# A change to a kernel

A Trainium2 kernel in Tile. Each change is traced through the code before it is run; then its result is given, and at the end why.

## The inputs

From the reference program:

~~~python
kernel_name = 'mk_perceiver_d2_seqx_r4_3895b4'
~~~

The reference program's inputs, by name, type and shape:

~~~text
x: float32 [64, 32, 256]
ctx_1024: float32 [64, 257, 256]
mask_SxS2_ik1: int32 [32, 257]
L0_xattn_Wq: float32 [256, 256]
L0_xattn_bq: float32 [256]
L0_xattn_Wk: float32 [256, 256]
L0_xattn_bk: float32 [256]
L0_xattn_Wv: float32 [256, 256]
L0_xattn_bv: float32 [256]
L0_attn_ln1_g: float32 [256]
L0_attn_ln1_b: float32 [256]
L0_attn_ln2_g: float32 [256]
L0_attn_ln2_b: float32 [256]
L0_attn_time_decay: float32 [256]
L0_attn_time_first: float32 [256]
L0_attn_tm_k: float32 [1, 1, 256]
L0_attn_tm_v: float32 [1, 1, 256]
L0_attn_tm_r: float32 [1, 1, 256]
L0_attn_Wk: float32 [256, 256]
L0_attn_Wv: float32 [256, 256]
L0_attn_Wr: float32 [256, 256]
L0_attn_Wo: float32 [256, 256]
L0_attn_cm_k: float32 [1, 1, 256]
L0_attn_cm_r: float32 [1, 1, 256]
L0_attn_Wck: float32 [1024, 256]
L0_attn_Wcr: float32 [256, 256]
L0_attn_Wcv: float32 [256, 1024]
L0_ffn_Wg: float32 [256, 8]
L0_ffn_We: float32 [8, 256, 256]
L0_ffn_be: float32 [8, 256]
L1_xattn_wq: float32 [256, 256]
L1_xattn_wk: float32 [128, 256]
L1_xattn_wv: float32 [128, 256]
L1_xattn_wo: float32 [256, 256]
L1_xattn_ln_gamma: float32 [256]
L1_xattn_ln_beta: float32 [256]
L1_attn_in_proj_w: float32 [1024, 256]
L1_attn_in_proj_b: float32 [1024]
L1_attn_conv_w: float32 [512, 1, 4]
L1_attn_conv_b: float32 [512]
L1_attn_x_proj_w: float32 [33, 512]
L1_attn_x_proj_b: float32 [33]
L1_attn_A_log: float32 [512, 16]
L1_attn_D: float32 [512]
L1_attn_out_proj_w: float32 [256, 512]
L1_attn_out_proj_b: float32 [256]
L1_attn_ln_gamma: float32 [256]
L1_attn_ln_beta: float32 [256]
L1_ffn_gate_w: float32 [8, 256]
L1_ffn_gate_b: float32 [8]
L1_ffn_rms_w: float32 [8]
L1_ffn_w1: float32 [8, 256, 512]
L1_ffn_b1: float32 [8, 512]
L1_ffn_w2: float32 [8, 512, 256]
L1_ffn_b2: float32 [8, 256]
~~~

## The kernel

This version passes the check below. Parts that the changes do not touch are left out, as marked.

~~~python
from contextlib import ExitStack
import concourse.bass as bass
import concourse.tile as tile
from concourse import mybir
from concourse.masks import make_identity
from concourse._compat import with_exitstack
F32 = mybir.dt.float32
BF16 = mybir.dt.bfloat16
I32 = mybir.dt.int32
AF = mybir.ActivationFunctionType
ALU = mybir.AluOpType
AX = mybir.AxisListType
P = 128
NB, T, S, D = 64, 32, 257, 256
NTOK = NB * T
NT = NTOK // P
NBLK = 4
BT = NTOK // NBLK
NEG = -1.0e9
BIG = -1.0e38
MAGIC = 12582912.0
LN_EPS = 1e-5
RMS_EPS = 1e-6
F32_EPS = 1.1920928955078125e-07
_CHAN = [
# ... lines 26 to 38 left out
NCHAN = _n
class Ctx:
    pass
def _consts(k):
    nc, c = k.nc, k.const
    k.ident = c.tile([P, P], F32, name="ident", tag="ident")
    make_identity(nc, k.ident)
    k.identb = c.tile([P, P], BF16, name="identb", tag="identb")
    nc.vector.tensor_copy(k.identb, k.ident)
    k.ones = c.tile([P, P], F32, name="ones", tag="ones")
    nc.gpsimd.memset(k.ones, 1.0)
    k.eps = {}
    for j, e in enumerate((LN_EPS, RMS_EPS, F32_EPS)):
        k.eps[e] = c.tile([P, 1], F32, name=f"eps{j}", tag=f"eps{j}")
        nc.gpsimd.memset(k.eps[e], e)
    k.bmask = c.tile([P, 4], F32, name="bmask", tag="bmask")
    nc.vector.tensor_reduce(k.bmask, k.ident.rearrange("p (j n) -> p j n", n=32), AX.X, ALU.add)
    k.chan = c.tile([P, NCHAN], F32, name="chan", tag="chan")
    nc.scalar.dma_start(k.chan, k.i["chan"])
def _chan(k, name, j=0):
    at = CHAN_AT[name] + j
    return k.chan[:, at : at + 1]
def _rsqrt(k, out, in_, scale, eps):
    n = in_.shape[0]
    k.nc.scalar.activation(out, in_, AF.Sqrt, bias=k.eps[eps][:n], scale=scale)
    k.nc.vector.reciprocal(out, out)
def _stats(k, tiles, tag):
    nc = k.nc
    mv = k.small.tile([P, 4, 2], F32, name="mv", tag=f"mv{tag}")
    for j, t in enumerate(tiles):
        st = k.small.tile([P, 6], F32, name="st", tag="st")
        nc.vector.bn_stats(st, t)
        nc.vector.bn_aggr(mv[:, j, :], st)
    rstd = k.small.tile([P, 4], F32, name="rstd", tag=f"rstd{tag}")
    _rsqrt(k, rstd, mv[:, :, 1], 1.0, LN_EPS)
    return mv, rstd
def _norm(k, out, x, mv, rstd, j):
    k.nc.vector.tensor_scalar(out, x, mv[:, j, 0:1], rstd[:, j : j + 1], ALU.subtract, ALU.mult)
def _to_channels(k, tiles, evac):
    for c in range(2):
        ps = k.psa.tile([P, BT], F32, name="tps", tag="a")
        for j, t in enumerate(tiles):
            k.nc.tensor.transpose(ps[:, j * P : (j + 1) * P], t[:, c * P : (c + 1) * P], k.ident)
        evac(c, ps)
def _load_w(k, pool, name, nk, n, eng=None):
    t = pool.tile([P, nk, n], F32, name=f"w_{name}", tag=f"w_{name}")
    (eng or k.nc.sync).dma_start(t, k.i[name].rearrange("(k p) n -> p k n", p=P))
    return t
def stage0(k):
    nc, i = k.nc, k.i
    with ExitStack() as es:
        w = es.enter_context(k.tc.tile_pool(name="w0", bufs=1))
        blk = es.enter_context(k.tc.tile_pool(name="blk0", bufs=2))
        ld = es.enter_context(k.tc.tile_pool(name="ld0", bufs=2))
        wk = es.enter_context(k.tc.tile_pool(name="wk0", bufs=2))
# ... lines 94 to 96 left out
        bv = w.tile([1, D], F32, name="bv", tag="bv")
        nc.scalar.dma_start(bv, i["L0_xattn_bv"])
        mask = w.tile([P, S], I32, name="mask", tag="mask")
        for j in range(4):
            nc.scalar.dma_start(mask[32 * j : 32 * j + 32, :], i["mask_SxS2_ik1"])
        off = w.tile([P, S], I32, name="off", tag="off")
        nc.vector.tensor_scalar(off, mask, 0.0, None, ALU.is_equal)
        neg = w.tile([P, S], F32, name="neg", tag="neg")
        nc.gpsimd.memset(neg, NEG)
        for b in range(NBLK):
# ... lines 107 to 109 left out
            for j in range(4):
                t = wk.tile([P, D], F32, name="xn", tag="xn", bufs=4)
                _norm(k, t, xs[j], mv, rstd, j)
                xn.append(t)
            xnT = blk.tile([P, 2, BT], F32, name="xnT", tag="xnT", bufs=1)
            _to_channels(k, xn, lambda c, ps: nc.scalar.copy(xnT[:, c, :], ps))
            qT = blk.tile([P, 2, BT], F32, name="qT", tag="qT", bufs=1)
            for o in range(2):
                ps = k.psa.tile([P, BT], F32, name="qps", tag="a")
# ... lines 119 to 121 left out
            qk = blk.tile([P, 2, BT], F32, name="qk", tag="qk")
            for d in range(2):
                ps = k.psa.tile([P, BT], F32, name="qkps", tag="a")
# ... lines 125 to 127 left out
            qb = k.small.tile([P, 4], F32, name="qb", tag="qb")
            ps = k.psb.tile([P, 4], F32, name="qbps", tag="b")
# ... lines 130 to 136 left out
            for j in range(4):
                g = 4 * b + j
                cT = ld.tile([P, 4, 2, S], F32, name="cT", tag="cT")
                nc.sync.dma_start(cT, i["ctxT"][g])
                cn = ld.tile([P, 4, 2, D], F32, name="cn", tag="cn")
                for e in range(4):
                    nc.sync.dma_start(cn[:, e], i["ctx"][4 * g + e, 0 : 2 * P, :].rearrange("(m p) d -> p m d", p=P))
                cl = ld.tile([4, D], F32, name="cl", tag="cl")
                nc.sync.dma_start(cl, i["ctx"][4 * g : 4 * g + 4, 2 * P, :])
                _quant_ctx(k, cn.rearrange("p e m d -> p (e m) d"), 8, P, k.cq[:, 8 * g : 8 * g + 8, :], k.cdq[:, 8 * g : 8 * g + 8], wk)
                sc = k.psa.tile([P, S], F32, name="sc", tag="a")
# ... lines 148 to 154 left out
                s = wk.tile([P, S], F32, name="s", tag="s")
                nc.vector.tensor_scalar(s, sc, qb[:, j : j + 1], None, ALU.add)
                nc.vector.copy_predicated(s, off, neg)
                nm = k.small.tile([P, 1], F32, name="nm", tag="nm")
                nc.vector.tensor_reduce(nm, s, AX.X, ALU.max, negate=True)
                sm = k.small.tile([P, 1], F32, name="sm", tag="sm")
                p = wk.tile([P, S], F32, name="p", tag="p")
                nc.scalar.activation(p, s, AF.Exp, bias=nm, accum_out=sm)
                rs = k.small.tile([P, 1], F32, name="rs", tag="rs")
                nc.vector.reciprocal(rs, sm)
                pl = k.small.tile([P, 4], F32, name="pl", tag="pl")
                nc.vector.tensor_scalar(pl, k.bmask, p[:, 2 * P : 2 * P + 1], None, ALU.mult)
                pt_ps = k.psb.tile([P, 3, P], F32, name="pt_ps", tag="b")
# ... lines 168 to 170 left out
                pt = wk.tile([P, 3, P], F32, name="pt", tag="pt")
                nc.scalar.copy(pt[:, 0:2, :], pt_ps[:, 0:2, :])
                nc.scalar.copy(pt[0:4, 2, :], pt_ps[0:4, 2, :])
                av_ps = k.psb.tile([P, D], F32, name="av_ps", tag="b")
# ... lines 175 to 179 left out
                av = wk.tile([P, D], F32, name="av", tag="av")
                nc.scalar.activation(av, av_ps, AF.Copy, scale=rs)
                avT_ps = k.psb.tile([P, 2, P], F32, name="avT_ps", tag="b")
                for c in range(2):
                    nc.tensor.transpose(avT_ps[:, c, :], av[:, c * P : (c + 1) * P], k.ident)
                avT = wk.tile([P, 2, P], F32, name="avT", tag="avT")
                nc.scalar.copy(avT, avT_ps)
                o_ps = k.psb.tile([P, D], F32, name="o_ps", tag="b")
# ... lines 188 to 191 left out
def _quant_ctx(k, src, nt, n, ints, dq, pool):
    nc = k.nc
    ss = k.small.tile([P, 8], F32, name="ss", tag="q_ss")
    for t in range(nt):
        junk = pool.tile([P, D], F32, name="junk", tag="junk", bufs=1)
        nc.scalar.activation(junk[:n], src[:, t, :], AF.Square, accum_out=ss[:n, t : t + 1])
    rr = k.small.tile([P, 8], F32, name="rr", tag="q_rr")
    _rsqrt(k, rr[:n, :nt], ss[:n, :nt], 1.0 / D, RMS_EPS)
    _quant_tail(k, src, nt, n, rr, ints, dq, pool)
def _quant_tail(k, src, nt, n, rr, ints, dq, pool):
    nc = k.nc
    am = k.small.tile([P, 8], F32, name="am", tag="q_am")
# ... lines 204 to 207 left out
    sc = k.small.tile([P, 8], F32, name="qsc", tag="q_sc")
# ... lines 209 to 211 left out
    r = pool.tile([P, nt, D], F32, name="r", tag="q_r", bufs=1)
# ... lines 213 to 215 left out
def _shift_mix(k, pool, hT, names):
    nc = k.nc
    d = pool.tile([P, 2, 16, T], F32, name="d", tag="u")
# ... lines 219 to 225 left out
    for n in names:
        o = pool.tile([P, 2, 16, T], F32, name="mix", tag="u")
# ... lines 228 to 231 left out
def stage1(k):
    nc, i = k.nc, k.i
    with ExitStack() as es:
        w = es.enter_context(k.tc.tile_pool(name="w1", bufs=1))
        u = es.enter_context(k.tc.tile_pool(name="u1", bufs=9))
        wk = es.enter_context(k.tc.tile_pool(name="wk1", bufs=1))
# ... lines 238 to 240 left out
        wdec = w.tile([P, 2], F32, name="wdec", tag="wdec")
# ... lines 242 to 244 left out
        wt = w.tile([P, 2, 16, T + 1], F32, name="wt", tag="wt")
# ... lines 246 to 248 left out
        def padded(name, fill):
            t = w.tile([P, 2, 16, T + 1], F32, name=name, tag=name)
            nc.gpsimd.memset(t, fill)
            return t
        hT, kp = padded("hT", 0.0), padded("kp", BIG)
        e1b, e2b, e2bv, vp = (padded(n, 0.0) for n in ("e1b", "e2b", "e2bv", "vp"))
        def seq(t):
            return t.rearrange("p c b t -> p (c b t)")
        def cur(t):
            return t[:, :, :, 1:].rearrange("p c b t -> p (c b) t")
        def prev(t):
            return t[:, :, :, 0:T].rearrange("p c b t -> p (c b) t")
        def flat(t):
            return t.rearrange("p c b t -> p (c b) t")
        def new(name="u"):
            return u.tile([P, 2, 16, T], F32, name=name, tag="u")
        def new_p(name):
            return u.tile([P, 2, 16, T + 1], F32, name=name, tag="u")
        def project(wname, xT, evac):
            for o in range(2):
                ps = k.psa.tile([P, BT], F32, name="prj", tag="a")
                for c in range(2):
                    nc.tensor.matmul(ps, wT[wname][:, c, o * P : (o + 1) * P], xT[:, c, :], start=c == 0, stop=c == 1)
                evac(o, ps)
        def norm_to(xs, scales, g, b):
            def evac(c, ps):
                nc.scalar.activation(
                    hT[:, c, :, 1:], ps.rearrange("p (b t) -> p b t", t=T), AF.Identity,
                    bias=_chan(k, b, c), scale=_chan(k, g, c),
                )
            hn = []
            for j in range(4):
                t = wk.tile([P, D], F32, name="hn", tag="hn", bufs=4)
                nc.vector.tensor_scalar(t, xs[j], scales[0][:, j, 0:1], scales[1][:, j : j + 1], ALU.subtract, ALU.mult)
                hn.append(t)
            _to_channels(k, hn, evac)
        for b in range(NBLK):
# ... lines 286 to 288 left out
            for j in range(4):
                t = wk.tile([P, D], F32, name="xn", tag="xn", bufs=6)
                _norm(k, t, xs[j], mv, rstd, j)
                xn.append(t)
            r2 = k.small.tile([P, 4], F32, name="r2", tag="r2")
            nc.vector.tensor_tensor(r2, rstd, rstd, ALU.mult)
# ... lines 295 to 299 left out
            def seqs(ps):
                return ps.rearrange("p (b t) -> p b t", t=T)
# ... lines 302 to 305 left out
            pp = new_p("pp")
            nc.vector.tensor_tensor_scan(seq(pp), seq(wt), seq(kp), BIG, ALU.add, ALU.max)
            t1 = new("t1")
            nc.vector.tensor_tensor(flat(t1), prev(pp), cur(wt), ALU.add)
            nc.vector.tensor_tensor(flat(t1), flat(t1), cur(pp), ALU.subtract)
            nc.scalar.activation(cur(e1b), flat(t1), AF.Exp)
            t2 = new("t2")
            nc.gpsimd.tensor_tensor(flat(t2), cur(kp), cur(pp), ALU.subtract)
            nc.scalar.activation(cur(e2b), flat(t2), AF.Exp)
            nc.gpsimd.tensor_tensor(cur(e2bv), cur(e2b), cur(vp), ALU.mult)
            aa, bb = new_p("aa"), new_p("bb")
            nc.vector.tensor_tensor_scan(seq(aa), seq(e1b), seq(e2bv), 0.0, ALU.mult, ALU.add)
            nc.vector.tensor_tensor_scan(seq(bb), seq(e1b), seq(e2b), 0.0, ALU.mult, ALU.add)
            p, e1, e2 = new("p"), new("e1"), new("e2")
            for c in range(2):
                uc = _chan(k, "L0_attn_time_first", c)
                nc.vector.scalar_tensor_tensor(p[:, c], kp[:, c, :, 1:], uc, pp[:, c, :, 0:T], ALU.add, ALU.max)
                nc.vector.scalar_tensor_tensor(e2[:, c], kp[:, c, :, 1:], uc, p[:, c], ALU.add, ALU.subtract)
            nc.gpsimd.tensor_tensor(flat(e1), prev(pp), flat(p), ALU.subtract)
            nc.scalar.activation(e2, e2, AF.Exp)
            nc.scalar.activation(e1, e1, AF.Exp)
            num, den = new("num"), new("den")
            nc.vector.tensor_tensor(flat(den), flat(e1), prev(bb), ALU.mult)
            nc.vector.tensor_tensor(flat(den), flat(den), flat(e2), ALU.add)
            nc.vector.reciprocal(flat(den), flat(den))
            nc.gpsimd.tensor_tensor(flat(e2), flat(e2), cur(vp), ALU.mult)
            nc.vector.tensor_tensor(flat(num), flat(e1), prev(aa), ALU.mult)
            nc.vector.tensor_tensor(flat(num), flat(num), flat(e2), ALU.add)
            nc.gpsimd.tensor_tensor(flat(sr), flat(sr), flat(den), ALU.mult)
            nc.vector.tensor_tensor(flat(num), flat(num), flat(sr), ALU.mult)
            rw = num.rearrange("p c b t -> p c (b t)")
            for j in range(4):
                ps = k.psb.tile([P, D], F32, name="wo", tag="b")
                for c in range(2):
                    nc.tensor.matmul(ps, rw[:, c, j * P : (j + 1) * P], wT["o"][:, c, :], start=c == 0, stop=c == 1)
                nc.vector.tensor_tensor(xn[j], ps, xn[j], ALU.add)
                nc.gpsimd.tensor_tensor(xs[j], xs[j], xn[j], ALU.add)
            mv2, rstd2 = _stats(k, xn, "1b")
            norm_to(xn, (mv2, rstd2), "L0_attn_ln2_g", "L0_attn_ln2_b")
            xk, xr = _shift_mix(k, u, hT, ["L0_attn_cm_k", "L0_attn_cm_r"])
            kk = wk.tile([P, 8, BT], F32, name="kk", tag="kk")
            for h in range(8):
                ps = k.psa.tile([P, BT], F32, name="ck", tag="a")
                for c in range(2):
                    nc.tensor.matmul(ps, wck[:, c, h * P : (h + 1) * P], xk[:, c, :], start=c == 0, stop=c == 1)
                nc.scalar.activation(kk[:, h, :], ps, AF.Relu)
                nc.gpsimd.tensor_tensor(kk[:, h, :], kk[:, h, :], kk[:, h, :], ALU.mult)
            for j in range(4):
                r = slice(j * P, (j + 1) * P)
                ps = k.psb.tile([P, D], F32, name="cr", tag="b")
                for c in range(2):
                    nc.tensor.matmul(ps, xr[:, c, r], wT["cr"][:, c, :], start=c == 0, stop=c == 1)
                sg = wk.tile([P, D], F32, name="sg", tag="sg", bufs=2)
                nc.scalar.activation(sg, ps, AF.Sigmoid)
                ps2 = k.psb.tile([P, D], F32, name="cv", tag="b")
                for h in range(8):
                    nc.tensor.matmul(ps2, kk[:, h, r], wcv[:, h, :], start=h == 0, stop=h == 7)
                nc.vector.tensor_tensor(sg, ps2, sg, ALU.mult)
                nc.gpsimd.tensor_tensor(xs[j], xs[j], sg, ALU.add)
def stage2(k):
    nc, i = k.nc, k.i
    E = 8
    with ExitStack() as es:
        w = es.enter_context(k.tc.tile_pool(name="w2", bufs=1))
        wk = es.enter_context(k.tc.tile_pool(name="wk2", bufs=2))
        wg = _load_w(k, w, "L0_ffn_Wg", 2, E)
        we = w.tile([P, 2, E, D], F32, name="we", tag="we")
        for c in range(2):
            nc.sync.dma_start(we[:, c], i["L0_ffn_We"][:, c * P : (c + 1) * P, :].rearrange("e p d -> p e d"))
        be = w.tile([E, D], F32, name="be", tag="be")
        nc.scalar.dma_start(be, i["L0_ffn_be"])
        before = w.tile([P, E, E], F32, name="before", tag="before")
        nc.gpsimd.memset(before, 0.0)
        for e in range(1, E):
            nc.gpsimd.memset(before[:, e, 0:e], 1.0)
        for b in range(NBLK):
            xs = k.x[4 * b : 4 * b + 4]
            mv, rstd = _stats(k, xs, "2")
            xn = []
            for j in range(4):
                t = wk.tile([P, D], F32, name="xn", tag="xn", bufs=8)
                _norm(k, t, xs[j], mv, rstd, j)
                xn.append(t)
            xT = wk.tile([P, 2, BT], F32, name="xT", tag="xT")
            _to_channels(k, xn, lambda c, ps: nc.scalar.copy(xT[:, c, :], ps))
            lg = k.psb.tile([P, 4, E], F32, name="lg", tag="b")
# ... lines 392 to 394 left out
            def rows(name):
                return k.small.tile([P, 4], F32, name=name, tag=name)
            def over(t):
                return t.unsqueeze(2).to_broadcast([P, 4, E])
            mx, sm = rows("mx"), rows("sm")
            pr = wk.tile([P, 4, E], F32, name="pr", tag="pr")
            nc.vector.tensor_reduce(mx, lg, AX.X, ALU.max)
            nc.vector.tensor_tensor(pr, lg, over(mx), ALU.subtract)
            nc.scalar.activation(pr, pr, AF.Exp)
            nc.vector.tensor_reduce(sm, pr, AX.X, ALU.add)
            nc.vector.reciprocal(sm, sm)
            nc.vector.tensor_tensor(pr, pr, over(sm), ALU.mult)
            mine = pr.unsqueeze(3).to_broadcast([P, 4, E, E])
            other = pr.unsqueeze(2).to_broadcast([P, 4, E, E])
            gt = wk.tile([P, 4, E, E], F32, name="gt", tag="gt")
            eq = wk.tile([P, 4, E, E], F32, name="eq", tag="eq")
            nc.vector.tensor_tensor(gt, other, mine, ALU.is_gt)
            nc.vector.tensor_tensor(eq, other, mine, ALU.is_equal)
            nc.vector.tensor_tensor(eq, eq, before.unsqueeze(1).to_broadcast([P, 4, E, E]), ALU.mult)
            nc.vector.tensor_tensor(gt, gt, eq, ALU.add)
            rank = wk.tile([P, 4, E], F32, name="rank", tag="rank")
            nc.vector.tensor_reduce(rank, gt, AX.X, ALU.add)
            nc.vector.tensor_scalar(rank, rank, 2.0, None, ALU.is_lt)
            nc.vector.tensor_tensor(pr, pr, rank, ALU.mult)
            nc.vector.tensor_reduce(sm, pr, AX.X, ALU.add)
            nc.vector.reciprocal(sm, sm)
            nc.vector.tensor_tensor(pr, pr, over(sm), ALU.mult)
            gT_ps = k.psb.tile([P, BT], F32, name="gT_ps", tag="b")
            for j in range(4):
                nc.tensor.transpose(gT_ps[0:E, j * P : (j + 1) * P], pr[:, j, :], k.ident)
            gT = wk.tile([E, BT], F32, name="gT", tag="gT")
            nc.scalar.copy(gT, gT_ps[0:E, :])
            for j in range(4):
                r = slice(j * P, (j + 1) * P)
                ps = k.psb.tile([P, D], F32, name="beps", tag="b")
                nc.tensor.matmul(ps, gT[:, r], be, start=True, stop=True)
                nc.vector.tensor_tensor(xs[j], ps, xs[j], ALU.add)
                for e in range(0, E, 2):
                    ps = k.psa.tile([P, 2, D], F32, name="weps", tag="a")
# ... lines 434 to 439 left out
def _weights_quant(k, w, wk):
# ... lines 441 to 443 left out
    for n in ("L1_xattn_wqT", "L1_xattn_wkvT", "L1_xattn_woT"):
        raw[n] = wk.tile([P, 2, D], F32, name=f"raw_{n}", tag="raw", bufs=3)
        nc.sync.dma_start(raw[n], i[n].rearrange("(k p) n -> p k n", p=P))
    sums = wk.tile([P, 4], F32, name="wsums", tag="wsums")
    for j, (_, n, lo, hi) in enumerate(parts):
        nc.vector.tensor_reduce(sums[:, j : j + 1], raw[n][:, :, lo:hi], AX.XY, ALU.add, apply_absolute_value=True)
    tot = k.psb.tile([P, 4], F32, name="wtot", tag="b")
    nc.tensor.matmul(tot, k.ones, sums, start=True, stop=True)
    mw = w.tile([P, 4], F32, name="mw", tag="mw")
    for j, (_, n, lo, hi) in enumerate(parts):
        nc.vector.tensor_scalar(mw[:, j : j + 1], tot[:, j : j + 1], 1.0 / ((hi - lo) * D), 1e-5, ALU.mult, ALU.max)
    sc = wk.tile([P, 4], F32, name="wsc", tag="wsc")
    nc.vector.reciprocal(sc, mw)
    wb = {n: w.tile([P, 2, D], BF16, name=f"b_{n}", tag=f"b_{n}") for n in raw}
    for j, (_, n, lo, hi) in enumerate(parts):
        r = wk.tile([P, 2, D], F32, name="wr", tag="wr")[:, :, 0 : hi - lo]
        nc.vector.tensor_scalar(r, raw[n][:, :, lo:hi], sc[:, j : j + 1], MAGIC, ALU.mult, ALU.add)
        nc.vector.tensor_scalar(r, r, MAGIC, 1.0, ALU.subtract, ALU.min)
        nc.vector.tensor_scalar(wb[n][:, :, lo:hi], r, -1.0, None, ALU.max)
    return wb["L1_xattn_wqT"], wb["L1_xattn_wkvT"], wb["L1_xattn_woT"], mw
def stage3(k):
    nc, i = k.nc, k.i
    with ExitStack() as es:
        w = es.enter_context(k.tc.tile_pool(name="w3", bufs=1))
        wk = es.enter_context(k.tc.tile_pool(name="wk3", bufs=2))
        wq, wkv, wo, mw = _weights_quant(k, w, wk)
        gamma = w.tile([P, D], F32, name="gamma", tag="gamma")
        beta = w.tile([P, D], F32, name="beta", tag="beta")
        nc.scalar.dma_start(gamma, i["L1_xattn_ln_gamma"].partition_broadcast(P))
        nc.scalar.dma_start(beta, i["L1_xattn_ln_beta"].partition_broadcast(P))
        half = w.tile([P, 2], F32, name="half", tag="half")
        nc.vector.tensor_reduce(half, k.ident.rearrange("p (i l d) -> p l i d", l=2, d=16), AX.XY, ALU.add)
        diag = w.tile([4, 4, 32], F32, name="diag", tag="diag")
        nc.vector.tensor_copy(diag, k.ident[0:4, 0:4].unsqueeze(2).to_broadcast([4, 4, 32]))
        pick = w.tile([NB, NB, 4], F32, name="pick", tag="pick")
        nc.vector.tensor_copy(pick, k.ident[0:NB, 0:NB].unsqueeze(2).to_broadcast([NB, NB, 4]))
        qsc = w.tile([P, 1], F32, name="qsc", tag="qsc")
        nc.vector.tensor_tensor(qsc, mw[:, 0:1], mw[:, 1:2], ALU.mult)
        nc.vector.tensor_scalar(qsc, qsc, 0.25, None, ALU.mult)
        last = w.tile([NB, 1, D], F32, name="last", tag="last")
        nc.sync.dma_start(last[:, 0, :], i["ctx"][:, 2 * P, :])
        lq = w.tile([NB, 1, D], BF16, name="lq", tag="lq")
        ldq = w.tile([NB, 1], F32, name="ldq", tag="ldq")
        _quant_ctx(k, last, 1, NB, lq, ldq, wk)
        lqT_ps = k.psb.tile([P, 2, NB], BF16, name="lqT_ps", tag="b")
        for c in range(2):
            nc.tensor.transpose(lqT_ps[:, c, :], lq[:, 0, c * P : (c + 1) * P], k.identb[0:NB, 0:NB])
        lqT = w.tile([P, 2, NB], BF16, name="lqT", tag="lqT")
        nc.scalar.copy(lqT, lqT_ps)
        lkv_ps = k.psb.tile([NB, D], F32, name="lkv_ps", tag="b")
        for c in range(2):
            nc.tensor.matmul(lkv_ps, lqT[:, c, :], wkv[:, c, :], start=c == 0, stop=c == 1)
        lkv = w.tile([NB, D], F32, name="lkv", tag="lkv")
        nc.vector.tensor_scalar(lkv, lkv_ps, ldq, None, ALU.mult)
        lkT_ps = k.psb.tile([P, NB], F32, name="lkT_ps", tag="b")
        nc.tensor.transpose(lkT_ps, lkv[:, 0:P], k.ident[0:NB, 0:NB])
        lkT = w.tile([P, NB], F32, name="lkT", tag="lkT")
        nc.scalar.copy(lkT, lkT_ps)
        for b in range(NBLK):
            xs = k.x[4 * b : 4 * b + 4]
            mv, rstd = _stats(k, xs, "3")
            xn = wk.tile([P, 4, D], F32, name="xn", tag="xn")
            for j in range(4):
                _norm(k, xn[:, j, :], xs[j], mv, rstd, j)
            rr = k.small.tile([P, 8], F32, name="rr", tag="q_rr")
# ... lines 509 to 511 left out
            xq = wk.tile([P, 4, D], BF16, name="xq", tag="xq")
            dq = k.small.tile([P, 4], F32, name="dq", tag="dq")
            _quant_tail(k, xn, 4, P, rr, xq, dq, wk)
            nc.vector.tensor_scalar(dq, dq, qsc, None, ALU.mult)
            o4 = wk.tile([P, 4, 4, 2, 2, 16], F32, name="o4", tag="o4")
            for j in range(4):
                g = 4 * b + j
                xqT_ps = k.psb.tile([P, 2, P], BF16, name="xqT_ps", tag="b")
                for c in range(2):
                    nc.tensor.transpose(xqT_ps[:, c, :], xq[:, j, c * P : (c + 1) * P], k.identb)
                xqT = wk.tile([P, 2, P], BF16, name="xqT", tag="xqT")
                nc.scalar.copy(xqT, xqT_ps)
                q_ps = k.psb.tile([P, D], F32, name="q_ps", tag="b")
                for c in range(2):
                    nc.tensor.matmul(q_ps, xqT[:, c, :], wq[:, c, :], start=c == 0, stop=c == 1)
                q = wk.tile([P, D], F32, name="q", tag="q")
                nc.vector.tensor_scalar(q, q_ps, dq[:, j : j + 1], None, ALU.mult)
                qT_ps = k.psb.tile([P, 2, 4, T], F32, name="qT_ps", tag="b")
                for h in range(2):
                    nc.tensor.transpose(qT_ps[:, h].rearrange("p e n -> p (e n)"), q[:, h * P : (h + 1) * P], k.ident)
                qm = wk.tile([P, 4, 2, 2, T], F32, name="qm", tag="qm")
                for l in range(2):
                    nc.vector.tensor_scalar(
                        qm[:, :, l].rearrange("p e g n -> p g e n"), qT_ps, half[:, l : l + 1], None, ALU.mult
                    )
                kT = wk.tile([P, 4, S], F32, name="kT", tag="kT")
                kv = wk.tile([P, 4, 2, D], F32, name="kv", tag="kv")
                for e in range(4):
                    cqT_ps = k.psb.tile([P, 2, 2, P], BF16, name="cqT_ps", tag="b")
# ... lines 541 to 543 left out
                    cqT = wk.tile([P, 2, 2, P], BF16, name="cqT", tag="cqT")
                    nc.scalar.copy(cqT, cqT_ps)
                    for m in range(2):
                        kv_ps = k.psb.tile([P, D], F32, name="kv_ps", tag="b")
                        for c in range(2):
                            nc.tensor.matmul(kv_ps, cqT[:, c, m, :], wkv[:, c, :], start=c == 0, stop=c == 1)
                        at = 8 * g + 2 * e + m
                        nc.scalar.activation(kv[:, e, m, :], kv_ps, AF.Copy, scale=k.cdq[:, at : at + 1])
                    kT_ps = k.psb.tile([P, 2, P], F32, name="kT_ps", tag="b")
                    for m in range(2):
                        nc.tensor.transpose(kT_ps[:, m, :], kv[:, e, m, 0:P], k.ident)
                    nc.vector.tensor_copy(kT[:, e, 0 : 2 * P], kT_ps.rearrange("p m n -> p (m n)"))
                nc.gpsimd.tensor_copy(kT[:, :, 2 * P], lkT[:, 4 * g : 4 * g + 4])
                vl_ps = k.psb.tile([4, 4, P], F32, name="vl_ps", tag="b")
                for e in range(4):
                    nc.tensor.matmul(vl_ps[:, e, :], pick[:, 4 * g + e, :], lkv[:, P : 2 * P], start=True, stop=True)
                vl = wk.tile([4, 4, P], F32, name="vl", tag="vl")
                nc.vector.tensor_tensor(
                    vl, vl_ps, diag.rearrange("i j c -> i (j c)").unsqueeze(1).to_broadcast([4, 4, P]), ALU.mult
                )
                for e in range(4):
                    p = wk.tile([P, 4, S], F32, name="p", tag="p")
                    nm = k.small.tile([P, 4], F32, name="nm", tag="nm3")
                    sm = k.small.tile([P, 4], F32, name="sm", tag="sm3")
                    for h in range(4):
                        r = slice(32 * h, 32 * h + 32)
                        sc = k.psa.tile([P, S], F32, name="sc", tag="a")
                        nc.tensor.matmul(sc, qm[r, e].rearrange("p l g n -> p (l g n)"), kT[r, e, :], start=True, stop=True)
                        nc.vector.tensor_reduce(nm[:, h : h + 1], sc, AX.X, ALU.max, negate=True)
                        nc.scalar.activation(p[:, h, :], sc, AF.Exp, bias=nm[:, h : h + 1], accum_out=sm[:, h : h + 1])
                    rs = k.small.tile([P, 4], F32, name="rs", tag="rs3")
                    nc.vector.reciprocal(rs, sm)
                    nc.vector.tensor_scalar(rs, rs, mw[:, 2:3], None, ALU.mult)
                    pt = wk.tile([P, 2, 4, P], F32, name="pt", tag="pt")
                    for m in range(2):
                        pt_ps = k.psa.tile([P, 4, P], F32, name="pt_ps", tag="a")
# ... lines 580 to 582 left out
                    pl_ps = k.psb.tile([4, P], F32, name="pl_ps", tag="b")
                    nc.tensor.transpose(pl_ps, p[:, :, 2 * P], k.ident)
                    pl = wk.tile([4, P], F32, name="pl", tag="pl")
                    nc.scalar.copy(pl, pl_ps)
                    o_ps = k.psb.tile([P, 4, 2, 16], F32, name="o_ps", tag="b")
# ... lines 588 to 596 left out
                    for l in range(2):
                        for gg in range(2):
                            r = slice(32 * (2 * l + gg), 32 * (2 * l + gg) + 32)
                            nc.vector.tensor_tensor(
                                o4[32 * e : 32 * e + 32, j, :, l, gg, :], o_ps[r, :, l, :],
                                rs[r, :].unsqueeze(2).to_broadcast([32, 4, 16]), ALU.mult,
                            )
            ot = [o4[:, j].rearrange("p i l g d -> p (i l g d)") for j in range(4)]
            mv, rstd = _stats(k, ot, "3b")
            y = wk.tile([P, 4, D], F32, name="y", tag="xn")
            for j in range(4):
                _norm(k, y[:, j, :], ot[j], mv, rstd, j)
            nc.gpsimd.tensor_tensor(y, y, gamma.unsqueeze(1).to_broadcast([P, 4, D]), ALU.mult)
            nc.gpsimd.tensor_tensor(y, y, beta.unsqueeze(1).to_broadcast([P, 4, D]), ALU.add)
            yq = wk.tile([P, 4, D], BF16, name="yq", tag="xq")
            dy = k.small.tile([P, 4], F32, name="dy", tag="dq")
            _quant_ctx(k, y, 4, P, yq, dy, wk)
            nc.vector.tensor_scalar(dy, dy, mw[:, 3:4], None, ALU.mult)
            for j in range(4):
                yqT_ps = k.psb.tile([P, 2, P], BF16, name="yqT_ps", tag="b")
                for c in range(2):
                    nc.tensor.transpose(yqT_ps[:, c, :], yq[:, j, c * P : (c + 1) * P], k.identb)
                yqT = wk.tile([P, 2, P], BF16, name="yqT", tag="xqT")
                nc.scalar.copy(yqT, yqT_ps)
                ps = k.psb.tile([P, D], F32, name="wo_ps", tag="b")
# ... lines 622 to 624 left out
def stage4(k):
    nc, i = k.nc, k.i
    N, C = 16, 4
    with ExitStack() as es:
        w = es.enter_context(k.tc.tile_pool(name="w4", bufs=1))
        wk = es.enter_context(k.tc.tile_pool(name="wk4", bufs=2))
        dram = es.enter_context(k.tc.tile_pool(name="dram4", bufs=2, space=bass.MemoryType.DRAM))
        win = _load_w(k, w, "L1_attn_in_projT", 2, 4 * D)
        wx = _load_w(k, w, "L1_attn_x_projT", C, 2 * N + 1)
        wout = _load_w(k, w, "L1_attn_out_projT", C, D)
        bx = w.tile([2 * N + 1, 1], F32, name="bx", tag="bx")
        nc.scalar.dma_start(bx, i["L1_attn_x_proj_b"])
        bout = w.tile([1, D], F32, name="bout", tag="bout")
        nc.scalar.dma_start(bout, i["L1_attn_out_proj_b"])
        gamma = w.tile([P, D], F32, name="gamma", tag="gamma")
        beta = w.tile([P, D], F32, name="beta", tag="beta")
        nc.scalar.dma_start(gamma, i["L1_attn_ln_gamma"].partition_broadcast(P))
        nc.scalar.dma_start(beta, i["L1_attn_ln_beta"].partition_broadcast(P))
        A = w.tile([P, C, N], F32, name="A", tag="A")
        nc.scalar.dma_start(A, i["L1_attn_A_log"].rearrange("(c p) n -> p c n", p=P))
        nc.scalar.activation(A, A, AF.Exp)
        nc.vector.tensor_scalar(A, A, -1.0, None, ALU.mult)
        dA = []
        for n in range(2):
            t = w.tile([P, C, 16, T], F32, name=f"dA{n}", tag=f"dA{n}")
            nc.gpsimd.memset(t[:, :, :, 0:1], 0.0)
            dA.append(t)
        xpad = w.tile([P, C, 16, T + 3], F32, name="xpad", tag="xpad")
        nc.gpsimd.memset(xpad[:, :, :, 0:3], 0.0)
        for b in range(NBLK):
            xs = k.x[4 * b : 4 * b + 4]
            mv, rstd = _stats(k, xs, "4")
            xn = []
            for j in range(4):
                t = wk.tile([P, D], F32, name="xn", tag="xn", bufs=6)
                _norm(k, t, xs[j], mv, rstd, j)
                xn.append(t)
            xT = wk.tile([P, 2, BT], F32, name="xT", tag="xT", bufs=1)
            _to_channels(k, xn, lambda c, ps: nc.scalar.copy(xT[:, c, :], ps))
            zs = wk.tile([P, C, BT], F32, name="zs", tag="zs", bufs=1)
            for o in range(8):
                ps = k.psa.tile([P, BT], F32, name="inps", tag="a")
                for c in range(2):
                    nc.tensor.matmul(ps, win[:, c, o * P : (o + 1) * P], xT[:, c, :], start=c == 0, stop=c == 1)
                bias = _chan(k, "L1_attn_in_proj_b", o)
                if o < C:
                    nc.scalar.activation(
                        xpad[:, o, :, 3:], ps.rearrange("p (b t) -> p b t", t=T), AF.Identity, bias=bias
                    )
                else:
                    nc.scalar.activation(zs[:, o - C, :], ps, AF.Silu, bias=bias)
            xc = wk.tile([P, C, 16, T], F32, name="xc", tag="xc")
            for c in range(C):
# ... lines 678 to 684 left out
            nc.scalar.activation(xc, xc, AF.Silu)
            xcf = xc.rearrange("p c b t -> p c (b t)")
            ssm_ps = k.psb.tile([2 * N + 1, BT], F32, name="ssm_ps", tag="b")
            for c in range(C):
                nc.tensor.matmul(ssm_ps, wx[:, c, :], xcf[:, c, :], start=c == 0, stop=c == C - 1)
            ssm = wk.tile([2 * N + 1, BT], F32, name="ssm", tag="ssm", bufs=1)
            nc.scalar.activation(ssm, ssm_ps, AF.Identity, bias=bx)
            dt = ssm[2 * N : 2 * N + 1, :]
            sp = wk.tile([2 * N + 1, 4, BT], F32, name="sp", tag="sp", bufs=1)
            e_, u_, r_, l_ = (sp[2 * N : 2 * N + 1, q, :] for q in range(4))
            nc.scalar.activation(e_, dt, AF.Abs)
            nc.scalar.activation(e_, e_, AF.Exp, scale=-1.0)
            nc.vector.tensor_scalar(u_, e_, 1.0, None, ALU.add)
            nc.scalar.activation(l_, u_, AF.Ln)
            nc.vector.reciprocal(r_, u_)
            nc.vector.scalar_tensor_tensor(e_, u_, 1.0, e_, ALU.subtract, ALU.subtract)
            nc.vector.tensor_tensor(e_, e_, r_, ALU.mult)
            nc.vector.tensor_tensor(l_, l_, e_, ALU.subtract)
            nc.vector.scalar_tensor_tensor(dt, dt, 0.0, l_, ALU.max, ALU.add)
            rows = dram.tile([2 * N + 1, BT], F32, name="rows", tag="rows")
            nc.scalar.dma_start(rows, ssm)
            dtb = wk.tile([P, BT], F32, name="dtb", tag="dtb")
            nc.sync.dma_start(dtb, rows[2 * N, :].partition_broadcast(P))
            dtx = wk.tile([P, C, BT], F32, name="dtx", tag="dtx", bufs=1)
            nc.vector.tensor_tensor(dtx, xcf, dtb.unsqueeze(1).to_broadcast([P, C, BT]), ALU.mult)
            y = wk.tile([P, C, BT], F32, name="y", tag="y")
            for c in range(C):
                nc.scalar.activation(y[:, c, :], xcf[:, c, :], AF.Copy, scale=_chan(k, "L1_attn_D", c))
            dt3 = dtb.rearrange("p (b t) -> p b t", t=T)
            bc_rows = rows[0 : 2 * N, :].rearrange("(two n) t -> n two t", two=2)
            for n in range(N):
                bc = wk.tile([P, 2, BT], F32, name="bc", tag="bc", bufs=3)
                nc.sync.dma_start(bc, bc_rows[n].partition_broadcast(P))
                da = dA[n % 2]
                for c in range(C):
                    nc.scalar.activation(da[:, c, :, 1:], dt3[:, :, 1:], AF.Exp, scale=A[:, c, n : n + 1])
                h = wk.tile([P, C, BT], F32, name="h", tag="h", bufs=3)
                nc.gpsimd.tensor_tensor(h, dtx, bc[:, 0:1, :].to_broadcast([P, C, BT]), ALU.mult)
                hf = h.rearrange("p c t -> p (c t)")
                nc.vector.tensor_tensor_scan(hf, da.rearrange("p c b t -> p (c b t)"), hf, 0.0, ALU.mult, ALU.add)
                nc.vector.tensor_tensor(h, h, bc[:, 1:2, :].to_broadcast([P, C, BT]), ALU.mult)
                nc.gpsimd.tensor_tensor(y[:, 0:2], y[:, 0:2], h[:, 0:2], ALU.add)
                nc.vector.tensor_tensor(y[:, 2:4], y[:, 2:4], h[:, 2:4], ALU.add)
            nc.vector.tensor_tensor(y, y, zs, ALU.mult)
            for j in range(4):
                ps = k.psb.tile([P, D], F32, name="outps", tag="b")
# ... lines 731 to 735 left out
            for j in range(4):
                _norm(k, xn[j], xn[j], mv, rstd, j)
                nc.gpsimd.tensor_tensor(xn[j], xn[j], gamma, ALU.mult)
                nc.gpsimd.tensor_tensor(xs[j], xs[j], beta, ALU.add)
                nc.gpsimd.tensor_tensor(xs[j], xs[j], xn[j], ALU.add)
def stage5(k, out):
    nc, i = k.nc, k.i
    E, H = 8, 32
    with ExitStack() as es:
        w = es.enter_context(k.tc.tile_pool(name="w5", bufs=1))
        wk = es.enter_context(k.tc.tile_pool(name="wk5", bufs=2))
        wg = _load_w(k, w, "L1_ffn_gate_wT", 2, E)
        bg = w.tile([1, E], F32, name="bg", tag="bg")
        nc.scalar.dma_start(bg, i["L1_ffn_gate_b"])
        rms = w.tile([P, E], F32, name="rms", tag="rms")
        nc.scalar.dma_start(rms, i["L1_ffn_rms_w"].partition_broadcast(P))
        b2 = w.tile([E, D], F32, name="b2", tag="b2")
        nc.scalar.dma_start(b2, i["L1_ffn_b2"])
        w1 = w.tile([P, 2, H, P], F32, name="w1", tag="w1")
        w2 = w.tile([P, H, D], F32, name="w2", tag="w2")
        w1d = i["L1_ffn_w1"].rearrange("e (c p) h -> c p e h", p=P)
        w2d = i["L1_ffn_w2"].rearrange("e (q p) d -> e p q d", p=P)
        for e in range(E):
            for c in range(2):
                nc.sync.dma_start(w1[:, c, 4 * e : 4 * e + 4, :].rearrange("p q h -> p (q h)"), w1d[c, :, e, :])
            nc.sync.dma_start(w2[:, 4 * e : 4 * e + 4, :], w2d[e])
        for b in range(NBLK):
            xs = k.x[4 * b : 4 * b + 4]
            mv, rstd = _stats(k, xs, "5")
            xn = []
            for j in range(4):
                t = wk.tile([P, D], F32, name="xn", tag="xn", bufs=4)
                _norm(k, t, xs[j], mv, rstd, j)
                xn.append(t)
            xT = wk.tile([P, 2, BT], F32, name="xT", tag="xT")
            _to_channels(k, xn, lambda c, ps: nc.scalar.copy(xT[:, c, :], ps))
            lg_ps = k.psa.tile([P, 4, E], F32, name="lg_ps", tag="a")
# ... lines 773 to 776 left out
            def rows(name):
                return k.small.tile([P, 4], F32, name=name, tag=name)
            def over(t):
                return t.unsqueeze(2).to_broadcast([P, 4, E])
            lg = wk.tile([P, 4, E], F32, name="lg", tag="lg")
            sq = wk.tile([P, 4, E], F32, name="sq", tag="sq")
            nc.vector.tensor_copy(lg, lg_ps)
            nc.vector.tensor_tensor(sq, lg, lg, ALU.mult)
            ms, mx, gt, gn = rows("ms"), rows("mx"), rows("gt"), rows("gn")
            nc.vector.tensor_reduce(ms, sq, AX.X, ALU.add)
            _rsqrt(k, ms, ms, 1.0 / E, F32_EPS)
            nc.vector.tensor_tensor(lg, lg, over(ms), ALU.mult)
            nc.vector.tensor_tensor(lg, lg, rms.unsqueeze(1).to_broadcast([P, 4, E]), ALU.mult)
            nc.vector.tensor_reduce(mx, lg, AX.X, ALU.max)
            nc.vector.tensor_tensor(lg, lg, over(mx), ALU.subtract)
            nc.scalar.activation(lg, lg, AF.Exp, scale=2.0)
            nc.vector.tensor_reduce(gt, lg, AX.X, ALU.add)
            nc.vector.reciprocal(gt, gt)
            nc.vector.tensor_scalar(gn, gt, 1e-6, None, ALU.add)
            nc.vector.reciprocal(gn, gn)
            nc.vector.tensor_tensor(gt, gt, gn, ALU.mult)
            acc = []
            for j in range(4):
                ps = k.psb.tile([P, D], F32, name="acc", tag="b")
                nc.tensor.matmul(ps, k.ones[0:E, :], b2, start=True, stop=False)
                acc.append(ps)
            def up(h):
                ps = k.psa.tile([P, BT], F32, name="up", tag="a")
                for c in range(2):
                    nc.tensor.matmul(ps, w1[:, c, h, :], xT[:, c, :], start=c == 0, stop=c == 1)
                t = wk.tile([P, BT], F32, name="hid", tag="hid", bufs=4)
                nc.scalar.activation(t, ps, AF.Gelu, bias=_chan(k, "L1_ffn_b1", h))
                return t
            def down(h, t):
                for j in range(4):
                    nc.tensor.matmul(acc[j], t[:, j * P : (j + 1) * P], w2[:, h, :], start=False, stop=h == H - 1)
            ahead = [up(0), up(1)]
            for h in range(H):
                if h + 2 < H:
                    ahead.append(up(h + 2))
                down(h, ahead.pop(0))
            for j in range(4):
                o = wk.tile([P, D], F32, name="o", tag="o", bufs=4)
                nc.vector.scalar_tensor_tensor(o, acc[j], gt[:, j : j + 1], xs[j], ALU.mult, ALU.add)
                nc.sync.dma_start(out[(4 * b + j) * P : (4 * b + j + 1) * P, :], o)
@with_exitstack
def perceiver_kernel(ctx: ExitStack, tc: tile.TileContext, i: dict, out: bass.AP):
# ... lines 824 to 826 left out
    k.const = ctx.enter_context(tc.tile_pool(name="const", bufs=1))
    k.small = ctx.enter_context(tc.tile_pool(name="small", bufs=3))
    k.psa = ctx.enter_context(tc.tile_pool(name="psa", bufs=4, space=bass.MemoryType.PSUM))
    k.psb = ctx.enter_context(tc.tile_pool(name="psb", bufs=4, space=bass.MemoryType.PSUM))
    xpool = ctx.enter_context(tc.tile_pool(name="x", bufs=1))
    k.x = []
    for t in range(NT):
        xt = xpool.tile([P, D], F32, name=f"x{t}", tag=f"x{t}")
        nc.sync.dma_start(xt, i["x"][t * P : (t + 1) * P, :])
        k.x.append(xt)
    _consts(k)
    with tc.tile_pool(name="cq", bufs=1) as cqp:
        k.cq = cqp.tile([P, 8 * NT, D], BF16, name="cq", tag="cq")
        k.cdq = cqp.tile([P, 8 * NT], F32, name="cdq", tag="cdq")
# ... lines 841 to 846 left out
def _layouts(inputs):
# ... lines 848 to 851 left out
    o = {
# ... lines 853 to 858 left out
        "L0_xattn_WvT": a["L0_xattn_Wv"].T,
        "L0_xattn_bv": a["L0_xattn_bv"][None, :],
    }
    for n in ("Wg", "We", "be"):
# ... lines 863 to 868 left out
    for n in ("in_proj", "x_proj", "out_proj"):
        o[f"L1_attn_{n}T"] = a[f"L1_attn_{n}_w"].T
    o["L1_attn_x_proj_b"] = a["L1_attn_x_proj_b"][:, None]
    o["L1_attn_out_proj_b"] = a["L1_attn_out_proj_b"][None, :]
    o["L1_ffn_gate_wT"] = a["L1_ffn_gate_w"].T
    o["L1_ffn_gate_b"] = a["L1_ffn_gate_b"][None, :]
    for n in ("rms_w", "w1", "w2", "b2"):
        o[f"L1_ffn_{n}"] = a[f"L1_ffn_{n}"]
# ... lines 877 to 882 left out
def kernel(**inputs):
# ... lines 884 to 887 left out
    for name, a in _layouts(inputs).items():
        arrays[f"in_{name}_dram"] = a
        args[name] = nc.dram_tensor(f"in_{name}_dram", a.shape, mybir.dt.from_np(a.dtype), kind="ExternalInput").ap()
    out = nc.dram_tensor("out_0_dram", (NTOK, D), F32, kind="ExternalOutput").ap()
# ... lines 892 to 896 left out
~~~

## The check

Each version is built for the chip and then run in the instruction-level simulator with its race detector on. The run must end, and the outputs must be finite and agree with the reference within bounds. A version can fail by a data race, a semaphore race, a deadlock, NaN or inf, wrong values, a read of memory that it has not written, or a refusal by the build. The simulator fills memory that was never written with NaN and refuses most reads of bytes that still belong to an earlier tile. Tile gives a tile its slot at its first write; tiles of one tag take their slots in the order in which the code first writes them, while other ready work may be reordered; a deadlock over slots is found when the kernel is built.

## Change 1, to the kernel above

~~~diff
--- before.py
+++ after.py
@@ -632,8 +632,10 @@
         win = _load_w(k, w, "L1_attn_in_projT", 2, 4 * D)
         wx = _load_w(k, w, "L1_attn_x_projT", C, 2 * N + 1)
         wout = _load_w(k, w, "L1_attn_out_projT", C, D)
-        bx = w.tile([2 * N + 1, 1], F32, name="bx", tag="bx")
-        nc.scalar.dma_start(bx, i["L1_attn_x_proj_b"])
+        bx = w.tile([2 * N, 1], F32, name="bx", tag="bx")
+        nc.scalar.dma_start(bx, i["L1_attn_x_proj_b"][0 : 2 * N, :])
+        bdt = w.tile([P, 1], F32, name="bdt", tag="bdt")
+        nc.scalar.dma_start(bdt, i["L1_attn_x_proj_b"][2 * N, :].partition_broadcast(P))
         bout = w.tile([1, D], F32, name="bout", tag="bout")
         nc.scalar.dma_start(bout, i["L1_attn_out_proj_b"])
         gamma = w.tile([P, D], F32, name="gamma", tag="gamma")
@@ -643,12 +645,9 @@
         A = w.tile([P, C, N], F32, name="A", tag="A")
         nc.scalar.dma_start(A, i["L1_attn_A_log"].rearrange("(c p) n -> p c n", p=P))
         nc.scalar.activation(A, A, AF.Exp)
-        nc.vector.tensor_scalar(A, A, -1.0, None, ALU.mult)
-        dA = []
-        for n in range(2):
-            t = w.tile([P, C, 16, T], F32, name=f"dA{n}", tag=f"dA{n}")
-            nc.gpsimd.memset(t[:, :, :, 0:1], 0.0)
-            dA.append(t)
+        nc.vector.tensor_scalar(A, A, -1.0, -1e-18, ALU.mult, ALU.min)
+        wdt = w.tile([P, C, P], F32, name="wdt", tag="wdt")
+        nc.vector.tensor_copy(wdt, wx[:, :, 2 * N : 2 * N + 1].to_broadcast([P, C, P]))
         xpad = w.tile([P, C, 16, T + 3], F32, name="xpad", tag="xpad")
         nc.gpsimd.memset(xpad[:, :, :, 0:3], 0.0)
         for b in range(NBLK):
@@ -656,14 +655,14 @@
             mv, rstd = _stats(k, xs, "4")
             xn = []
             for j in range(4):
-                t = wk.tile([P, D], F32, name="xn", tag="xn", bufs=6)
+                t = wk.tile([P, D], F32, name="xn", tag="xn", bufs=8)
                 _norm(k, t, xs[j], mv, rstd, j)
                 xn.append(t)
             xT = wk.tile([P, 2, BT], F32, name="xT", tag="xT", bufs=1)
             _to_channels(k, xn, lambda c, ps: nc.scalar.copy(xT[:, c, :], ps))
-            zs = wk.tile([P, C, BT], F32, name="zs", tag="zs", bufs=1)
+            zs = wk.tile([P, C, BT], F32, name="zs", tag="zs")
             for o in range(8):
-                ps = k.psa.tile([P, BT], F32, name="inps", tag="a")
+                ps = k.psb.tile([P, BT], F32, name="inps", tag="b")
                 for c in range(2):
                     nc.tensor.matmul(ps, win[:, c, o * P : (o + 1) * P], xT[:, c, :], start=c == 0, stop=c == 1)
                 bias = _chan(k, "L1_attn_in_proj_b", o)
@@ -684,47 +683,48 @@
                     )
             nc.scalar.activation(xc, xc, AF.Silu)
             xcf = xc.rearrange("p c b t -> p c (b t)")
-            ssm_ps = k.psb.tile([2 * N + 1, BT], F32, name="ssm_ps", tag="b")
+            ssm_ps = k.psb.tile([2 * N, BT], F32, name="ssm_ps", tag="b")
             for c in range(C):
-                nc.tensor.matmul(ssm_ps, wx[:, c, :], xcf[:, c, :], start=c == 0, stop=c == C - 1)
-            ssm = wk.tile([2 * N + 1, BT], F32, name="ssm", tag="ssm", bufs=1)
+                nc.tensor.matmul(ssm_ps, wx[:, c, 0 : 2 * N], xcf[:, c, :], start=c == 0, stop=c == C - 1)
+            ssm = wk.tile([2 * N, BT], F32, name="ssm", tag="ssm", bufs=1)
             nc.scalar.activation(ssm, ssm_ps, AF.Identity, bias=bx)
-            dt = ssm[2 * N : 2 * N + 1, :]
-            sp = wk.tile([2 * N + 1, 4, BT], F32, name="sp", tag="sp", bufs=1)
-            e_, u_, r_, l_ = (sp[2 * N : 2 * N + 1, q, :] for q in range(4))
-            nc.scalar.activation(e_, dt, AF.Abs)
+            rows = dram.tile([2 * N, BT], F32, name="rows", tag="rows")
+            nc.sync.dma_start(rows, ssm)
+            dt_ps = k.psb.tile([P, BT], F32, name="dt_ps", tag="b")
+            for c in range(C):
+                nc.tensor.matmul(dt_ps, wdt[:, c, :], xcf[:, c, :], start=c == 0, stop=c == C - 1)
+            dt = wk.tile([P, BT], F32, name="dt", tag="dt")
+            sp = wk.tile([P, 4, BT], F32, name="sp", tag="sp", bufs=1)
+            e_, u_, r_, l_ = (sp[:, q, :] for q in range(4))
+            nc.scalar.activation(dt, dt_ps, AF.Identity, bias=bdt)
+            nc.scalar.activation(e_, dt_ps, AF.Abs, bias=bdt)
             nc.scalar.activation(e_, e_, AF.Exp, scale=-1.0)
             nc.vector.tensor_scalar(u_, e_, 1.0, None, ALU.add)
             nc.scalar.activation(l_, u_, AF.Ln)
-            nc.vector.reciprocal(r_, u_)
+            nc.scalar.activation(r_, l_, AF.Exp, scale=-1.0)
             nc.vector.scalar_tensor_tensor(e_, u_, 1.0, e_, ALU.subtract, ALU.subtract)
             nc.vector.tensor_tensor(e_, e_, r_, ALU.mult)
             nc.vector.tensor_tensor(l_, l_, e_, ALU.subtract)
             nc.vector.scalar_tensor_tensor(dt, dt, 0.0, l_, ALU.max, ALU.add)
-            rows = dram.tile([2 * N + 1, BT], F32, name="rows", tag="rows")
-            nc.scalar.dma_start(rows, ssm)
-            dtb = wk.tile([P, BT], F32, name="dtb", tag="dtb")
-            nc.sync.dma_start(dtb, rows[2 * N, :].partition_broadcast(P))
-            dtx = wk.tile([P, C, BT], F32, name="dtx", tag="dtx", bufs=1)
-            nc.vector.tensor_tensor(dtx, xcf, dtb.unsqueeze(1).to_broadcast([P, C, BT]), ALU.mult)
+            dtx = wk.tile([P, C, BT], F32, name="dtx", tag="dtx")
+            nc.vector.tensor_tensor(dtx, xcf, dt.unsqueeze(1).to_broadcast([P, C, BT]), ALU.mult)
+            nc.vector.memset(dt.rearrange("p (b t) -> p b t", t=T)[:, :, 0:1], 1e20)
             y = wk.tile([P, C, BT], F32, name="y", tag="y")
             for c in range(C):
                 nc.scalar.activation(y[:, c, :], xcf[:, c, :], AF.Copy, scale=_chan(k, "L1_attn_D", c))
-            dt3 = dtb.rearrange("p (b t) -> p b t", t=T)
-            bc_rows = rows[0 : 2 * N, :].rearrange("(two n) t -> n two t", two=2)
+            bc_rows = rows.rearrange("(two n) t -> n two t", two=2)
             for n in range(N):
                 bc = wk.tile([P, 2, BT], F32, name="bc", tag="bc", bufs=3)
                 nc.sync.dma_start(bc, bc_rows[n].partition_broadcast(P))
-                da = dA[n % 2]
+                g = wk.tile([P, C, BT], F32, name="g", tag="g")
+                nc.gpsimd.tensor_tensor(g, dtx, bc[:, 0:1, :].to_broadcast([P, C, BT]), ALU.mult)
+                hc = wk.tile([P, C, BT], F32, name="hc", tag="hc")
                 for c in range(C):
-                    nc.scalar.activation(da[:, c, :, 1:], dt3[:, :, 1:], AF.Exp, scale=A[:, c, n : n + 1])
-                h = wk.tile([P, C, BT], F32, name="h", tag="h", bufs=3)
-                nc.gpsimd.tensor_tensor(h, dtx, bc[:, 0:1, :].to_broadcast([P, C, BT]), ALU.mult)
-                hf = h.rearrange("p c t -> p (c t)")
-                nc.vector.tensor_tensor_scan(hf, da.rearrange("p c b t -> p (c b t)"), hf, 0.0, ALU.mult, ALU.add)
-                nc.vector.tensor_tensor(h, h, bc[:, 1:2, :].to_broadcast([P, C, BT]), ALU.mult)
-                nc.gpsimd.tensor_tensor(y[:, 0:2], y[:, 0:2], h[:, 0:2], ALU.add)
-                nc.vector.tensor_tensor(y[:, 2:4], y[:, 2:4], h[:, 2:4], ALU.add)
+                    h = k.psa.tile([P, BT], F32, name="h", tag="a")
+                    nc.scalar.activation(h, dt, AF.Exp, scale=A[:, c, n : n + 1])
+                    nc.vector.tensor_tensor_scan(h, h, g[:, c, :], 0.0, ALU.mult, ALU.add)
+                    nc.vector.tensor_tensor(hc[:, c, :], h, bc[:, 1, :], ALU.mult)
+                nc.gpsimd.tensor_tensor(y, y, hc, ALU.add)
             nc.vector.tensor_tensor(y, y, zs, ALU.mult)
             for j in range(4):
                 ps = k.psb.tile([P, D], F32, name="outps", tag="b")
~~~

### Trace

1. The hunks, in order.
   - Hunk 1: `bx` shrinks to [32, 1]. New `bdt` [P, 1] holds element 32 of the bias on every partition.
   - Hunk 2: `A` is clamped with `ALU.min` to at most -1e-18. Both `dA` tiles and their column memsets go. New `wdt` [P, 4, 128] copies column 32 of `wx`.
   - Hunk 3: tag `xn` goes from 6 to 8 slots, `zs` from 1 to 2, and `inps` moves from `psa`/"a" to `psb`/"b".
   - Hunk 4: `ssm_ps`, `ssm` and `rows` become [32, 512]. New `dt_ps` is in tag "b" and new `dt` is [P, 512] with two slots. `sp` spans all partitions, `r_` becomes Exp(-l), and `dtb` goes. `dtx` has two slots, and `dt` gets a memset of 1e20 at t = 0. The loop over n uses new `g`, `hc` and a PSUM tile `h` of tag "a", and `y` is added whole on GpSimd.

2. Biases. `i["L1_attn_x_proj_b"]` comes from `a["L1_attn_x_proj_b"][:, None]`, and the old `bx` of [33, 1] fixes its length at 33. `[0 : 2 * N, :]` is [32, 1] and fills `bx` exactly. `[2 * N, :]` is one element, which `.partition_broadcast(P)` turns into [128, 1], the shape of `bdt`. Both are written before the block loop reads them.

3. `A`. Line `nc.vector.tensor_scalar(A, A, -1.0, -1e-18, ALU.mult, ALU.min)` gives min(-exp(A_log), -1e-18). For ordinary values such as -1 or -16 the clamp changes nothing. Where it acts, the difference in the exponent is at most about 1e-18 times dt. The clamp ensures that A times 1e20 is at most -100.

4. `wdt` and the projection. `wx` is [P, 4, 33], so `wx[:, :, 2 * N : 2 * N + 1]` is [P, 4, 1], broadcast to [P, 4, 128]. The matmul with `wdt[:, c, :]` gives out[m, t] = sum over k of wx[k, c, 32] * xc[k, c, t], identical for every m. Over c = 0..3, `start` holds at 0 and `stop` at 3. The output is 512 fp32, or 2048 bytes: exactly one bank. `dt_ps` is therefore the old dt row on all 128 partitions, which removes the trip through DRAM for row 32. B and C stay in rows 0..31 of `ssm_ps` through `wx[:, c, 0 : 2 * N]`.

5. Does the softplus still hold? `dt` = x + b, and `e_` = |x + b| because the bias precedes the function. Then `e_` = exp(-|x|), `u_` = 1 + e, `l_` = ln u and `r_` = exp(-l_) = 1/u. The correction is ((u - 1) - e) * r, subtracted from `l_`. The approximation in `r_` multiplies a rounding residue near 1e-7, so it cannot matter. `max(dt, 0) + l_` ends the chain. `r_` reads `l_` before `l_` is rewritten, and Tile orders that write after the read. ScalarE reads `dt_ps` twice, and PSUM is legal for ScalarE.

6. Does the memset spoil `dtx`? `dtx` reads `dt` in `nc.vector.tensor_tensor(dtx, xcf, dt.unsqueeze(1)...)`. The memset follows on the same tile, so Tile's write-after-read tracking keeps it later. The Exp reads come after the memset as read-after-write. `dtx` at t = 0 therefore holds the true dt.

7. Is the state reset at each of the 16 sequences? At t = 0, Exp gets A * 1e20. For A = -1 this is -1e20 and for -16 it is -1.6e21; both are finite, and Exp gives 0. At the clamp it is exp(-100), about 4e-44. The scan gives h = da * h_prev + g = g to fp32 at positions 0, 32, ..., 480. At t = 1 the factor is exp(A * dt), as before. Position 0 of each channel group also starts from 0.0. The old scan crossed the c boundary with a 0 factor, so four separate scans agree. No infinity meets a zero, because h is finite.

8. The PSUM scan. `nc.scalar.activation(h, dt, AF.Exp, ...)` writes all 512 columns of `h`, so no unwritten word is read. `tensor_tensor_scan(h, h, g[:, c, :], ...)` has one PSUM input and one SBUF input. The Trainium skill's PSUM page allows VectorE at most one tensor input from PSUM, and requires 4-byte writes there; both are met. Output equals the first input at identical addresses, so element t is read before it is replaced, and no halved 2-port access applies with PSUM. Next, `hc[:, c, :]` = `h` * `bc[:, 1, :]`, again one PSUM input. GpSimd touches only `g`, `dtx`, `bc`, `y` and `hc`, all in SBUF.

9. Can ScalarE and VectorE collide on a bank? `psa` has 4 slots of one bank. Trip n = 0 uses c = 0..3 on slots 0..3; n = 1, c = 0 returns to slot 0 and waits for the release after the multiply into `hc[:, 0]`. While ScalarE fills slot 1, VectorE works in slot 0, a different bank. Within one tile the Exp, scan and multiply are chained by dependencies. Engine writes leave the written-bits alone; the next printed matmul groups in "a" (`up` in stage 5) begin with `start=c == 0`, so leftover values are not accumulated.

10. Slots and deadlock. In tag "b", eight `inps` tiles pass through four slots, each released by its single evacuation. Next come `ssm_ps`, `dt_ps` and four `outps`. For n = 2, `g` and `hc` reuse slot 0: `g` waits for the four scans of n = 0, and `hc` waits for the add of n = 0 into `y`. That add needs only the four multiplies of n = 0, none of which needs anything from n = 2. For n = 15 the pattern is the same. `bc` with 3 slots is released by `g` and the multiplies. Across blocks, `dt`, `dtx`, `zs` and `xn` only gain slots. No cycle forms.

11. DRAM. `nc.sync.dma_start(rows, ssm)` writes all 32 rows, and `bc_rows[n]` reads rows n and 16 + n. One queue does not order dependent DMAs, as the Trainium skill's DMA page warns, but `rows` is a Tile tile and Tile inserts the completion wait. The rearrange of 32 as (2, 16) closes exactly.

12. Space, per partition. Before, w4 is about 41,492 bytes; minus 16,384 for `dA`, plus 2,048 and 4, gives 27,160. wk4 after: xn 8,192, xT 4,096, zs 16,384, xc 16,384, ssm 2,048, dt 4,096, sp 8,192, dtx 16,384, y 16,384, bc 12,288, g 16,384, hc 16,384, total 137,216. With x at 16,384 that is 180,760 against roughly 212,992. The constants and small statistics tiles are a few KiB. `cq` at 66,048 would already have overflowed the old stage 4 (152,084 + 16,384 + 66,048), so it is closed by then. PSUM stays at 4 + 4 banks.

13. Removed names. `dA`, `dt3` and `dtb` have no printed reader left. Parts of stage4 are left out; the conv lines and the lines after `outps` precede or follow the rewritten region.

14. Weighing. No step found a fault. The riskiest new access is the in-place scan in PSUM, closed by its single PSUM input `h` beside the SBUF `g`. Next is the reset through 1e20, closed by the clamp at -1e-18 and by the memset's place after `dtx`. The forecast is a pass, with leftover risk in unseen lines and builder checks.

Verdict before the run: it passes the check (chance of passing: 88 in 100).

### Result

The version passed the check. It also gave the right result on a Trainium2 chip.

## Why change 1 passed

A near version produced NaN or inf:

~~~text
NonfiniteError: dt.float32@dt_9675_set:[[512, 128], [1, 512]]_scaled_and_biased has 2048 nonfinite elements, 3.125%
~~~

From that version to this one:

~~~diff
--- before.py
+++ after.py
@@ -646,5 +646,5 @@
         nc.scalar.dma_start(A, i["L1_attn_A_log"].rearrange("(c p) n -> p c n", p=P))
         nc.scalar.activation(A, A, AF.Exp)
-        nc.vector.tensor_scalar(A, A, -1.0, -1e-30, ALU.mult, ALU.min)
+        nc.vector.tensor_scalar(A, A, -1.0, -1e-18, ALU.mult, ALU.min)
         wdt = w.tile([P, C, P], F32, name="wdt", tag="wdt")
         nc.vector.tensor_copy(wdt, wx[:, :, 2 * N : 2 * N + 1].to_broadcast([P, C, P]))
@@ -709,5 +709,5 @@
             dtx = wk.tile([P, C, BT], F32, name="dtx", tag="dtx")
             nc.vector.tensor_tensor(dtx, xcf, dt.unsqueeze(1).to_broadcast([P, C, BT]), ALU.mult)
-            nc.vector.memset(dt.rearrange("p (b t) -> p b t", t=T)[:, :, 0:1], -BIG)
+            nc.vector.memset(dt.rearrange("p (b t) -> p b t", t=T)[:, :, 0:1], 1e20)
             y = wk.tile([P, C, BT], F32, name="y", tag="y")
             for c in range(C):
~~~

The delicate place is the state reset. `dA` is gone, with its memset zeros in column 0 and an Exp that covered only `1:`. Now Exp runs over all of `dt`, so each of the 16 sequences in a row after the first (which starts from the scan's initial 0.0) restarts only if Exp yields about 0 where `dt` was overwritten.

The near version wrote `-BIG`, which is 1e38. The simulator reported 2048 nonfinite elements in `dt_9675_set..._scaled_and_biased`, the value of scale * in + bias before Exp. 2048 is 128 partitions * 16 sequence starts, 1/32 of 65,536, so only the memset columns overflowed, on every partition. fp32 ends near 3.4e38, so an `A` beyond about -3.4 in magnitude suffices. The values of `A_log` are not printed; the message shows that such an `A` occurred.

With 1e20, overflow needs a magnitude above about 3.4e18. The smaller constant needs the larger clamp: -1e-30 * 1e20 is -1e-10 and Exp gives 1, no reset (not run). -1e-18 * 1e20 is -100 and Exp gives about 4e-44. The two edits belong together. That a nonfinite `scale * in + bias` before Exp fails comes from the message. `dtx` reads `dt` before the memset, and Tile keeps that order.

The trace in hindsight. The forecast was right. Step 7 decided it: finite products at 1e20, backed by the clamp of step 3. Its sample values -1 and -16 were assumed, since `A_log` is not printed.

Step 10 is false in "That add needs only the four multiplies of n = 0": it also reads `y`, which the four `AF.Copy` activations wrote. No cycle follows.

The byte sums of step 12 recount correctly (27,160, 137,216, 180,760; old 152,084). Its constants and `cq` lifetime rested partly on left-out lines, as did step 9's claim about later users of tag "a", among them `lg_ps`.

The result settles the build, the slots and the in-place PSUM scan in the simulator; the separate chip run gave the right result.

To carry over. When a zeroed decay is replaced by Exp of a scale times a sentinel, check both ends: the largest scale must keep the product finite in fp32 before Exp, and the smallest clamped scale must still drive Exp to about 0.
